# Early-phase rescheduling: transpose PSUM banks, split up-projection matmuls, and reordered ScalarE, VectorE and GpSimd work around the second batch

A Trainium2 kernel in raw Bass, reviewed for correctness before it was run.

## The reference

~~~python
import numpy as np
import jax
import jax.numpy as jnp
def _softmax(x, axis=-1):
    return jax.nn.softmax(x, axis=axis)
def _gelu(x):
    return jax.nn.gelu(x, approximate=True)
def _silu(x):
    return jax.nn.silu(x)
def _sigmoid(x):
    return jax.nn.sigmoid(x)
def _layernorm(x, axis=-1, eps=1e-05):
    m = jnp.mean(x, axis=axis, keepdims=True)
    v = jnp.var(x, axis=axis, keepdims=True)
    return (x - m) / jnp.sqrt(v + eps)
def _scatter_add(tgt, idx, src, axis=0):
    return tgt.at[idx].add(src)
def _segment_sum(src, seg, n):
    return jax.ops.segment_sum(src, seg, n)
kernel_name = 'mk_xattn_ffn_d1_seqx_r4_eeae9d'
def setup_inputs(seed: int=0):
    np.random.seed(seed)
    _w = jnp.asarray
    def _rec_inputs():
        import jax
        import jax.numpy as jnp
        _rk = jax.random.key(seed)
        x = -0.000125 + 0.9999 * jax.random.normal(jax.random.fold_in(_rk, 1), (2, 512, 1024), jnp.float32)
        _lenS = 512 - jax.random.randint(jax.random.fold_in(_rk, 7), (2,), 0, max(1, 512 // 4) + 1, jnp.int32)
        _lenS2 = 1024 - jax.random.randint(jax.random.fold_in(_rk, 8), (2,), 0, max(1, 1024 // 4) + 1, jnp.int32)
        _ctx_4096P = jax.random.normal(jax.random.fold_in(_rk, 11), (2, 16, 1024), jnp.float32)
        _ctx_4096c = jax.random.dirichlet(jax.random.fold_in(_rk, 511), 0.3 * jnp.ones((16,), jnp.float32), (2, 1024))
        _ctx_4096t = jnp.einsum('bsk,bkd->bsd', _ctx_4096c, _ctx_4096P)
        _ctx_4096t = _ctx_4096t * jax.lax.rsqrt(jnp.mean(jnp.square(_ctx_4096t)) + 1e-12) * 0.953939
        ctx_4096 = -5.72187e-05 + 0.999849 * (_ctx_4096t + 0.3 * jax.random.normal(jax.random.fold_in(_rk, 611), (2, 1024, 1024), jnp.float32))
        return (x, ctx_4096)
    x, ctx_4096 = _rec_inputs()
    def _L0_xattn_setup():
        import jax, jax.numpy as jnp
        import numpy as np
        QMIN = 0.0
        QMAX = 255.0
        def fake_quant(x, scale, zp):
            s = scale.reshape(())
            z = zp.reshape(())
            q = jnp.clip(jnp.round(x / s + z), QMIN, QMAX)
            return (q - z) * s
        key = jax.random.key(seed)
        k1, k2 = jax.random.split(key)
        B, M, K, N = (4, 512, 1024, 1024)
        x1 = jax.random.normal(k1, (B, M, K), dtype=jnp.float32)
        x2 = jax.random.normal(k2, (B, K, N), dtype=jnp.float32)
        x1_scale = jnp.full((1,), 8.0 / 255.0, dtype=jnp.float32)
        x1_zp = jnp.full((1,), 128.0, dtype=jnp.float32)
        x2_scale = jnp.full((1,), 8.0 / 255.0, dtype=jnp.float32)
        x2_zp = jnp.full((1,), 128.0, dtype=jnp.float32)
        return {'x1': x1, 'x2': x2, 'x1_scale': x1_scale, 'x1_zp': x1_zp, 'x2_scale': x2_scale, 'x2_zp': x2_zp}
    _L0_xattn_all = _L0_xattn_setup()
    _L0_xattn_in = {k: v for k, v in _L0_xattn_all.items() if k in ('x1_scale', 'x1_zp', 'x2_scale', 'x2_zp')}
    del _L0_xattn_all
    def _L0_ffn_setup():
        import jax, jax.numpy as jnp
        import numpy as np
        GROUP = 64
        def dequant_q40(w, s, out_features, in_features):
            msb = w >> 4
            lsb = (w & 15 ^ 8) - 8
            g = jnp.concatenate([msb, lsb], axis=1).reshape(-1, GROUP)
            deq = g.astype(s.dtype) * s[:, None]
            return deq.reshape(out_features, in_features)
        key = jax.random.key(seed)
        ks = jax.random.split(key, 7)
        dim, hidden = (1024, 2752)
        B, S = (2, 512)
        def packed(k, din, dout):
            return jax.random.randint(k, (din * dout // GROUP // 2, GROUP), -128, 128, dtype=jnp.int32)
        def scales(k, din, dout):
            return (jax.random.uniform(k, (din * dout // GROUP,), dtype=jnp.float32) + 0.5) * 0.01
        x = jax.random.normal(ks[0], (B, S, dim), dtype=jnp.float32)
        w1 = packed(ks[1], dim, hidden)
        s1 = scales(ks[2], dim, hidden)
        w2 = packed(ks[3], hidden, dim)
        s2 = scales(ks[4], hidden, dim)
        w3 = packed(ks[5], dim, hidden)
        s3 = scales(ks[6], dim, hidden)
        return {'x': x, 'w1': w1, 's1': s1, 'w2': w2, 's2': s2, 'w3': w3, 's3': s3}
    _L0_ffn_all = _L0_ffn_setup()
    _L0_ffn_in = {k: v for k, v in _L0_ffn_all.items() if k in ('w1', 's1', 'w2', 's2', 'w3', 's3')}
    del _L0_ffn_all
    return {'x': x, 'ctx_4096': ctx_4096, 'L0_xattn_x1_scale': _L0_xattn_in['x1_scale'], 'L0_xattn_x1_zp': _L0_xattn_in['x1_zp'], 'L0_xattn_x2_scale': _L0_xattn_in['x2_scale'], 'L0_xattn_x2_zp': _L0_xattn_in['x2_zp'], 'L0_ffn_w1': _L0_ffn_in['w1'], 'L0_ffn_s1': _L0_ffn_in['s1'], 'L0_ffn_w2': _L0_ffn_in['w2'], 'L0_ffn_s2': _L0_ffn_in['s2'], 'L0_ffn_w3': _L0_ffn_in['w3'], 'L0_ffn_s3': _L0_ffn_in['s3']}
def reference(x, ctx_4096, L0_xattn_x1_scale, L0_xattn_x1_zp, L0_xattn_x2_scale, L0_xattn_x2_zp, L0_ffn_w1, L0_ffn_s1, L0_ffn_w2, L0_ffn_s2, L0_ffn_w3, L0_ffn_s3):
    import jax
    import jax.numpy as jnp
    def _L0_xattn_ref(x1, x2, x1_scale, x1_zp, x2_scale, x2_zp):
        import jax, jax.numpy as jnp
        import numpy as np
        QMIN = 0.0
        QMAX = 255.0
        def fake_quant(x, scale, zp):
            s = scale.reshape(())
            z = zp.reshape(())
            q = jnp.clip(jnp.round(x / s + z), QMIN, QMAX)
            return (q - z) * s
        q1 = fake_quant(x1, x1_scale, x1_zp)
        q2 = fake_quant(x2, x2_scale, x2_zp)
        return jnp.matmul(q1, q2)
    def _L0_ffn_ref(x, w1, s1, w2, s2, w3, s3):
        import jax, jax.numpy as jnp
        import numpy as np
        GROUP = 64
        def dequant_q40(w, s, out_features, in_features):
            msb = w >> 4
            lsb = (w & 15 ^ 8) - 8
            g = jnp.concatenate([msb, lsb], axis=1).reshape(-1, GROUP)
            deq = g.astype(s.dtype) * s[:, None]
            return deq.reshape(out_features, in_features)
        dim = x.shape[-1]
        hidden = w1.shape[0] * w1.shape[1] * 2 // dim
        W1 = dequant_q40(w1, s1, hidden, dim)
        W3 = dequant_q40(w3, s3, hidden, dim)
        W2 = dequant_q40(w2, s2, dim, hidden)
        a = jnp.einsum('bsd,hd->bsh', x, W1)
        b = jnp.einsum('bsd,hd->bsh', x, W3)
        h = jax.nn.silu(a) * b
        return jnp.einsum('bsh,dh->bsd', h, W2)
    x = x + _L0_xattn_ref(_layernorm(x, axis=-1), ctx_4096, L0_xattn_x1_scale, L0_xattn_x1_zp, L0_xattn_x2_scale, L0_xattn_x2_zp)
    x = x + _L0_ffn_ref(_layernorm(x, axis=-1), L0_ffn_w1, L0_ffn_s1, L0_ffn_w2, L0_ffn_s2, L0_ffn_w3, L0_ffn_s3)
    return x
_drawn_inputs = setup_inputs
def setup_inputs(seed=0):
    import zlib
    import numpy as np
    out = dict(_drawn_inputs(seed))
    spreads = {}
    factors = {}
    for name, (base, spread) in spreads.items():
        noise = np.random.default_rng([zlib.crc32(name.encode()), seed]).standard_normal(out[name].shape)
        drawn = base * np.exp(spread * noise) if base else spread * noise
        out[name] = jnp.asarray(drawn.astype(out[name].dtype))
    for name, factor in factors.items():
        out[name] = (out[name] * factor).astype(out[name].dtype)
    return out
~~~

## The kernel before

This version passed the check below.

~~~python
from contextlib import ExitStack
import concourse.bass as bass
from concourse import mybir
P = 128
Q = 32
NQ = P // Q
D = 1024
ROWS = 1024
NB = 2
TT = ROWS // P
TPB = TT // NB
HALF = 512
GROUP = 64
HID = 2752
NG = HID // GROUP
SLOTS = 11
PER_Q = 10
PAIRS = 5
KC = D // P
HB = HID // Q
UB = (D // 2) // Q
EPS = 1e-5
CENTER = 128.0
ROUND = float(2 ** 23)
X_SCALE = float(2 ** 10)
W_SCALE = float(2 ** 10)
H_SHIFT = 13
ALU = mybir.AluOpType
ACT = mybir.ActivationFunctionType
F32 = mybir.dt.float32
F16 = mybir.dt.float16
BF16 = mybir.dt.bfloat16
I32 = mybir.dt.int32
AX = mybir.AxisListType
RABS = bass.bass_isa.ReduceOp.absmax
def build(nc, x, ctx_in, s_x1, z_x1, s_x2, z_x2, w1, s1, w2, s2, w3, s3, out):
    x_rows = x.rearrange("b (t p) d -> p (b t) d", p=P)
    out_rows = out.rearrange("b (t p) d -> p (b t) d", p=P)
    ctx_rows = ctx_in.rearrange("b (k p) n -> p (b k) n", p=P)
    w13_rows = [w.rearrange("(h j) c -> h (j c)", j=8) for w in (w1, w3)]
    s13_rows = [s.rearrange("(b q g) -> q b g", q=Q, g=16) for s in (s1, s3)]
    w2_pairs = w2.rearrange("(b q i) c -> q b i c", q=Q, i=NG)
    s2_pairs = s2.rearrange("(b q g) -> q b g", q=Q, g=2 * NG)
    with ExitStack() as es:
        def sb(name, shape, dt):
            return es.enter_context(nc.sbuf_tensor(name, shape, dt))
        def sem(name):
            return es.enter_context(nc.semaphore(name))
        x2 = sb("x2", [P, TT, D], F32)
        xT = sb("xT", [P, 2, KC, ROWS], F16)
        w13T = sb("w13T", [P, 2, 2, 2, KC, 256], F16)
        w2T = sb("w2T", [P, 2, 2, 2, 2, HALF], F16)
        ctxq = w2T[:, :, :, :, :, :].rearrange("p a b c d n -> p (a b c d n)").bitcast(BF16) \
            .rearrange("p (k n) -> p k n", k=KC)
        hT = sb("hT", [P, 2, 2, 2, ROWS], F16)
        raw13 = sb("raw13", [P, 2, 2, NQ, 2, GROUP], I32)
        land = sb("land", [P, 4, D], F32)
        land_more = w13T[:, 1, :, :, :, :].rearrange("p m h k n -> p (m h k n)").bitcast(F32) \
            .rearrange("p (r n) -> p r n", r=4)
        ctx_at = [land[:, r, :] for r in range(4)] + [land_more[:, r, :] for r in range(4)]
        raw2 = land[:, 0:3, :].bitcast(I32)
        raw2e = raw2[:, 0, :].rearrange("p (b c) -> p b c", c=GROUP)
        raw2o = raw2[:, 1:3, :].rearrange("p t n -> p (t n)").rearrange("p (b i c) -> p b i c", i=2, c=GROUP)
        w4 = sb("w4", [P, 2, D], I32)
        wt = sb("wt", [P, 2, D], F32)
        hbuf = sb("hbuf", [P, 2, HALF], F32)
        vbuf = sb("vbuf", [P, 2, D], F32)
        aq = [hT[:, i // 2, 1, i % 2, :].bitcast(BF16) for i in range(TPB)]
        aT = sb("aT", [P, KC, HALF], BF16)
        ccol = sb("ccol", [P, 2, HALF], F32)
        s13n = hT[:, 0, 0, :, :].rearrange("p e n -> p (e n)").bitcast(F32)[:, 0:2 * HB * 4] \
            .rearrange("p (m b g) -> p m b g", m=2, g=4)
        s13 = sb("s13", [P, 2, SLOTS, 2, NQ, 4], F32)
        s2t = sb("s2t", [P, UB, 53], F32)
        s2l = sb("s2l", [P, UB, 44], F32)
        ident = sb("ident", [P, P], F32)
        identb = sb("identb", [P, P], BF16)
        ones = sb("ones", [P, P], BF16)
        cst = sb("cst", [P, 16], F32)
        stats = sb("stats", [P, TPB, 2, 6], F32)
        mv = sb("mv", [P, TPB, 2], F32)
        rst = sb("rst", [P, TPB], F32)
        lnA = sb("lnA", [P, NB, TPB], F32)
        lnB = sb("lnB", [P, NB, TPB], F32)
        ln2A = sb("ln2A", [P, NB, TPB], F32)
        rsum = sb("rsum", [P, NB, TPB], F32)
        rterm = sb("rterm", [P, NB, TPB], F32)
        smax = sb("smax", [P, 4], F32)
        gmax = sb("gmax", [P, 4], F32)
        sinv = sb("sinv", [P, 4], F32)
        sc = sb("sc", [P, 8], F32)
        ps = es.enter_context(nc.psum_tensor("ps", [P, 8, HALF], F32))
        S1, Z1, S2, Z2, R1, R2, D1, D2, S12, CS, CB, RS, TMP = range(13)
        def c(i):
            return cst[:, i:i + 1]
        CW1, CW3, CW2, SA, SH, SO = range(6)
        def k(i):
            return sc[:, i:i + 1]
        cst_in = sem("cst_in")
        x_in = [sem(f"x_in{t}") for t in range(TT)]
        ctx_in_s = [sem(f"ctx_in{r}") for r in range(8)]
        s13_in = sem("s13_in")
        s2_in = sem("s2_in")
        raw13_in = [sem("raw1_in"), sem("raw3_in")]
        raw2_in = sem("raw2_in")
        zeroed = sem("zeroed")
        consts = sem("consts")
        s13_sorted = sem("s13_sorted")
        vchain = sem("vchain")
        cst_ok = sem("cst_ok")
        smax_ok = sem("smax_ok")
        gmax_ok = sem("gmax_ok")
        sc_ok = sem("sc_ok")
        s2_scaled = sem("s2_scaled")
        var_ok = sem("var_ok")
        std_ok = sem("std_ok")
        ln1_ok = sem("ln1_ok")
        x_scaled = sem("x_scaled")
        x_rounded = sem("x_rounded")
        rterm_ok = sem("rterm_ok")
        ctx_scaled = sem("ctx_scaled")
        ctx_whole = sem("ctx_whole")
        x_whole = sem("x_whole")
        ctx_rounded = sem("ctx_rounded")
        aT_psum = sem("aT_psum")
        aT_ok = sem("aT_ok")
        s1_done = sem("s1_done")
        ccol_ok = sem("ccol_ok")
        s1_read = sem("s1_read")
        x2_ok = sem("x2_ok")
        x_plus = sem("x_plus")
        scratch_ok = sem("scratch_ok")
        xn_ok = sem("xn_ok")
        xT_psum = sem("xT_psum")
        xT_hi = sem("xT_hi")
        xT_lo = sem("xT_lo")
        unpacked = sem("unpacked")
        weighed = sem("weighed")
        turned = sem("turned")
        w_hi = sem("w_hi")
        w_lo = sem("w_lo")
        w_lo_pool = sem("w_lo_pool")
        f1_done = sem("f1_done")
        silu_ok = sem("silu_ok")
        h_ok = sem("h_ok")
        h_hi = sem("h_hi")
        h_lo = sem("h_lo")
        f2_done = sem("f2_done")
        f2_added = sem("f2_added")
        out_done = sem("out_done")
        block = es.enter_context(nc.Block())
        def piece_up_odd(v):
            return 4 + 12 * v
        def piece_down(v):
            return 8 + 12 * v
        def piece_up_even(v):
            return 12 + 12 * v
        LAST_DOWN = 4 + 12 * PAIRS
        def s1_bank(b, h, o):
            return (5 * h + o + 2 * b) % 6
        def xT_bank(m):
            return 4 + m % 4
        @block.sync
        def _(sp):
            def load_x(t):
                sp.dma_start(x2[:, t, :], x_rows[:, t, :]).then_inc(x_in[t], 16)
            def load_up(m, first):
                for quad in range(NQ):
                    row, step, n = first
                    for e in range(2):
                        src = bass.AP(w13_rows[m].tensor, (row + Q * e) * 512 + 128 * quad,
                                      [[512, Q], [step * 512, n], [1, 128]])
                        sp.dma_start(raw13[Q * quad:Q * quad + Q, m, e, 0:n, :, :].rearrange("p a j c -> p a (j c)"),
                                     src).then_inc(raw13_in[m], 16)
            def load_down(v):
                for a in range(NQ):
                    p0 = Q * a
                    even = bass.AP(w2.tensor, (5 * a + v) * GROUP, [[NG * GROUP, Q], [Q * NG * GROUP, UB], [1, GROUP]])
                    odd = bass.AP(w2.tensor, (5 * a + 21 + v) * GROUP,
                                  [[NG * GROUP, Q], [Q * NG * GROUP, UB], [1, 2 * GROUP]])
                    sp.dma_start(raw2e[p0:p0 + Q], even).then_inc(raw2_in, 16)
                    sp.dma_start(raw2o[p0:p0 + Q].rearrange("p b i c -> p b (i c)"), odd).then_inc(raw2_in, 16)
            def load_ctx(n):
                if n >= KC:
                    sp.wait_ge(ctx_rounded, n - KC + 1)
                sp.dma_start(ctx_at[n % KC], ctx_rows[:, n, :]).then_inc(ctx_in_s[n % KC], 16)
            for t in range(TPB):
                load_x(t)
            for i, a in enumerate((s_x1, z_x1, s_x2, z_x2)):
                sp.dma_start(cst[:, i:i + 1], a.partition_broadcast(P)).then_inc(cst_in, 16)
            for n in range(KC):
                load_ctx(n)
            for m in range(2):
                for a in range(NQ):
                    sp.dma_start(s13n[Q * a:Q * a + Q, m, :, :], s13_rows[m][:, :, 4 * a:4 * a + 4]).then_inc(s13_in, 16)
            load_up(0, (0, PER_Q * GROUP, NQ))
            load_up(1, (0, PER_Q * GROUP, NQ))
            for t in range(TPB, TT):
                load_x(t)
            for a in range(NQ):
                sp.dma_start(s2t[Q * a:Q * a + Q, :, :], s2_pairs[:, :, PER_Q * a:PER_Q * a + 53]).then_inc(s2_in, 16)
            for a in range(3):
                sp.dma_start(s2l[Q * a:Q * a + Q, :, :], s2_pairs[:, :, 40 + a:84 + a]).then_inc(s2_in, 16)
            for n in range(KC, 2 * KC):
                load_ctx(n)
            for m in range(2):
                sp.wait_ge(unpacked, 2 * m + 2)
                load_up(m, (GROUP, PER_Q * GROUP, NQ))
            sp.wait_ge(ctx_rounded, 2 * KC)
            load_down(0)
            with sp.Fori(1, PAIRS) as v:
                for m in range(2):
                    sp.wait_ge(unpacked, 12 * v - 8 + 2 * m + 2)
                    load_up(m, (2 * v * GROUP, PER_Q * GROUP, NQ))
                sp.wait_ge(unpacked, 12 * v)
                load_down(v)
                for m in range(2):
                    sp.wait_ge(unpacked, 12 * v + 2 * m + 2)
                    load_up(m, ((2 * v + 1) * GROUP, PER_Q * GROUP, NQ))
            for m in range(2):
                sp.wait_ge(unpacked, piece_up_odd(PAIRS - 1) + 2 * m + 2)
                load_up(m, (PAIRS * 2 * NQ * GROUP, GROUP, 3))
            sp.wait_ge(unpacked, piece_down(PAIRS - 1) + 4)
            for a in range(3):
                p0 = Q * a
                for row, dst in (((40 + a) // 2, raw2e[p0:p0 + Q]), ((40 + a + NG) // 2, raw2o[p0:p0 + Q, :, 0, :])):
                    sp.dma_start(dst, w2_pairs[:, :, row, :]).then_inc(raw2_in, 16)
            for t in range(TT):
                sp.wait_ge(f2_added, 16 * PAIRS + 2 * t + 2)
                sp.dma_start(out_rows[:, t, :], x2[:, t, :]).then_inc(out_done, 16)
            sp.wait_ge(out_done, 16 * TT)
        @block.gpsimd
        def _(pool):
            nc.gpsimd.memset(ident[:, :], 0.0).then_inc(zeroed, 1)
            nc.gpsimd.memset(identb[:, :], 0.0).then_inc(zeroed, 1)
            nc.gpsimd.memset(s13[:, :, SLOTS - 1, :, :, :], 0.0).then_inc(zeroed, 1)
            nc.gpsimd.memset(ones[:, :], 1.0).then_inc(consts, 1)
            pool.wait_ge(zeroed, 3)
            for t in (ident, identb):
                nc.gpsimd.affine_select(out=t[:, :], in_=t[:, :], compare_op=ALU.not_equal, fill=1.0, base=0,
                                        pattern=[[-1, P]], channel_multiplier=1).then_inc(consts, 1)
            pool.wait_ge(smax_ok, 2)
            nc.gpsimd.partition_all_reduce(gmax[:, 0:2], smax[:, 0:2], P, RABS).then_inc(gmax_ok, 1)
            def up_lo(first, sp_, m):
                for nib in range(2):
                    part = w13T[:, sp_, m, :, 4 * nib:4 * nib + 4, :].rearrange("p h k n -> p h (k n)")
                    pool.wait_ge(w_hi, first + nib + 1)
                    nc.gpsimd.tensor_tensor(part[:, 1, :], wt[:, nib, :], part[:, 0, :],
                                            ALU.subtract).then_inc(w_lo_pool, 1)
            def add_column_term(b, h):
                pool.wait_ge(ccol_ok, 2 * b + h + 1)
                for i in range(TPB):
                    pool.wait_ge(s1_read, 8 * b + 4 * h + i + 1)
                    cols = x2[:, TPB * b + i, HALF * h:HALF * h + HALF]
                    nc.gpsimd.tensor_tensor(cols, cols, ccol[:, h, :], ALU.add).then_inc(x2_ok, 1)
            add_column_term(0, 0)
            add_column_term(0, 1)
            up_lo(0, 0, 0)
            up_lo(2, 0, 1)
            up_lo(4, 1, 0)
            add_column_term(1, 0)
            add_column_term(1, 1)
            up_lo(6, 1, 1)
            pool.wait_ge(smax_ok, 3)
            nc.gpsimd.partition_all_reduce(gmax[:, 2:3], smax[:, 2:3], P, RABS).then_inc(gmax_ok, 1)
        @block.scalar
        def _(act):
            def std(n):
                if n == 0:
                    act.wait_ge(scratch_ok, 1)
                act.wait_ge(var_ok, n + 1)
                nc.scalar.activation(rst[:, :], mv[:, :, 1], ACT.Sqrt).then_inc(std_ok, 1)
            def scale_x(b):
                act.wait_ge(ln1_ok, b + 1)
                for i in range(TPB):
                    n = TPB * b + i
                    if n >= 2:
                        act.wait_ge(x_rounded, n - 1)
                    nc.scalar.activation(vbuf[:, n % 2, :], x2[:, n, :], ACT.Relu, scale=lnA[:, b, i:i + 1],
                                         bias=lnB[:, b, i:i + 1]).then_inc(x_scaled, 1)
            def scale_ctx(first, last):
                for n in range(first, last):
                    act.wait_ge(ctx_in_s[n % KC], 16 * (n // KC + 1))
                    nc.scalar.activation(ctx_at[n % KC], ctx_at[n % KC], ACT.Relu, scale=c(R2),
                                         bias=c(Z2)).then_inc(ctx_scaled, 1)
            def copy_aT(b, i):
                n = TPB * b + i
                act.wait_ge(aT_psum, n + 1)
                nc.scalar.copy(aT[:, :, P * i:P * i + P],
                               ps[:, 6 + n % 2, :].bitcast(BF16).rearrange("p (k t) -> p k t", k=KC)).then_inc(aT_ok, 1)
            def add_row_terms(b):
                act.wait_ge(rterm_ok, b + 1)
                for i in range(TPB):
                    n = TPB * b + i
                    nc.scalar.activation(x2[:, n, :], x2[:, n, :], ACT.Identity,
                                         bias=rterm[:, b, i:i + 1]).then_inc(x_plus, 1)
            def col_sum(b, h):
                act.wait_ge(s1_done, 10 * b + 5 * h + 1)
                if b:
                    act.wait_ge(x2_ok, 4 * (2 * b + h - 1))
                nc.scalar.activation(ccol[:, h, :], ps[:, s1_bank(b, h, 0), :], ACT.Identity, scale=c(CS),
                                     bias=c(CB)).then_inc(ccol_ok, 1)
            def turn_x_hi(b):
                for j in range(2 * TPB):
                    n = 2 * TPB * b + j
                    tt, cc = TPB * b + j // 2, 4 * (j % 2)
                    act.wait_ge(xT_psum, n + 1)
                    nc.scalar.copy(xT[:, 0, cc:cc + 4, P * tt:P * tt + P],
                                   ps[:, xT_bank(j), :].rearrange("p (k t) -> p k t", k=4)).then_inc(xT_hi, 1)
            def up_hi(first, sp_, m):
                for nib in range(2):
                    act.wait_ge(turned, first + nib + 1)
                    nc.scalar.copy(w13T[:, sp_, m, 0, 4 * nib:4 * nib + 4, :].rearrange("p k n -> p (k n)"),
                                   wt[:, nib, :]).then_inc(w_hi, 1)
            def down_hi(first, sp_, np_):
                for par in range(2):
                    act.wait_ge(turned, first + par + 1)
                    nc.scalar.copy(w2T[0:np_, sp_, 0, :, par, :],
                                   wt[0:np_, par, :].rearrange("p (e n) -> p e n", e=2)).then_inc(w_hi, 1)
            def silu(pos, e, sp_, th):
                act.wait_ge(f1_done, pos + 1)
                nc.scalar.activation(hbuf[:, e, :], ps[:, 2 * e, :], ACT.Silu, scale=k(SA)).then_inc(silu_ok, 1)
                act.wait_ge(h_ok, pos + 1)
                nc.scalar.copy(hT[:, 0, sp_, e, HALF * th:HALF * th + HALF], hbuf[:, e, :]).then_inc(h_hi, 1)
            act.wait_ge(consts, 1)
            nc.scalar.activation(rst[:, 0:1], ones[:, 0:1], ACT.Sqrt).then_inc(scratch_ok, 1)
            std(0)
            scale_x(0)
            scale_ctx(0, 2)
            for i in range(TPB):
                copy_aT(0, i)
            scale_ctx(2, KC)
            add_row_terms(0)
            col_sum(0, 0)
            up_hi(0, 0, 0)
            col_sum(0, 1)
            std(1)
            turn_x_hi(0)
            scale_ctx(KC, KC + 4)
            up_hi(2, 0, 1)
            std(2)
            scale_x(1)
            scale_ctx(KC + 4, 2 * KC)
            for i in range(TPB):
                copy_aT(1, i)
            act.wait_ge(sc_ok, 1)
            silu(0, 0, 0, 0)
            add_row_terms(1)
            silu(1, 1, 0, 0)
            up_hi(4, 1, 0)
            col_sum(1, 0)
            col_sum(1, 1)
            up_hi(6, 1, 1)
            std(3)
            turn_x_hi(1)
            silu(2, 0, 1, 0)
            silu(3, 1, 1, 0)
            act.wait_ge(s1_done, 20)
            down_hi(8, 0, P)
            silu(4, 0, 0, 1)
            down_hi(10, 1, P)
            silu(5, 1, 0, 1)
            act.wait_ge(f1_done, 6)
            up_hi(12, 0, 0)
            silu(6, 0, 1, 1)
            up_hi(14, 0, 1)
            silu(7, 1, 1, 1)
            with act.Fori(1, PAIRS) as v:
                act.wait_ge(f1_done, 8 * v)
                up_hi(piece_up_odd(v), 1, 0)
                silu(8 * v, 0, 0, 0)
                up_hi(piece_up_odd(v) + 2, 1, 1)
                silu(8 * v + 1, 1, 0, 0)
                act.wait_ge(f2_done, 16 * v)
                down_hi(piece_down(v), 0, P)
                silu(8 * v + 2, 0, 0, 1)
                down_hi(piece_down(v) + 2, 1, P)
                silu(8 * v + 3, 1, 0, 1)
                act.wait_ge(f1_done, 8 * v + 4)
                up_hi(piece_up_even(v), 0, 0)
                silu(8 * v + 4, 0, 1, 0)
                up_hi(piece_up_even(v) + 2, 0, 1)
                silu(8 * v + 5, 1, 1, 0)
                silu(8 * v + 6, 0, 1, 1)
                silu(8 * v + 7, 1, 1, 1)
            act.wait_ge(f2_done, 16 * PAIRS)
            down_hi(LAST_DOWN, 0, 3 * Q)
            for g in range(4):
                silu(8 * PAIRS + g, g % 2, 0, g // 2)
        @block.vector
        def _(dve):
            links = [0]
            def link(ins):
                links[0] += 1
                ins.then_inc(vchain, 1)
                dve.wait_ge(vchain, links[0])
            def mean_var(b, again):
                for i in range(TPB):
                    t = TPB * b + i
                    if again:
                        dve.wait_ge(x2_ok, 8 * b + 4 + i + 1)
                    else:
                        dve.wait_ge(x_in[t], 16)
                    for h in range(2):
                        ins = nc.vector.bn_stats(stats[:, i, h, :], x2[:, t, HALF * h:HALF * h + HALF])
                    link(ins)
                    ins = nc.vector.bn_aggr(mv[:, i, :], stats[:, i, :, :].rearrange("p h s -> p (h s)"))
                link(ins)
                nc.vector.tensor_scalar_add(mv[:, :, 1], mv[:, :, 1], EPS).then_inc(var_ok, 1)
            def norm_for_quant(b):
                dve.wait_ge(std_ok, 2 * b + 1)
                link(nc.vector.reciprocal(rst[:, :], rst[:, :]))
                link(nc.vector.tensor_scalar(lnA[:, b, :], rst[:, :], c(R1), None, ALU.mult))
                link(nc.vector.tensor_tensor(lnB[:, b, :], mv[:, :, 0], lnA[:, b, :], ALU.mult))
                nc.vector.tensor_scalar(lnB[:, b, :], lnB[:, b, :], -1.0, c(Z1), ALU.mult, ALU.add).then_inc(ln1_ok, 1)
            def round_x(b):
                for i in range(TPB):
                    n = TPB * b + i
                    dve.wait_ge(x_scaled, n + 1)
                    nc.vector.tensor_scalar(vbuf[:, n % 2, :], vbuf[:, n % 2, :], 255.0, ROUND,
                                            ALU.min, ALU.add).then_inc(x_whole, 1)
                    if b:
                        dve.wait_ge(aT_psum, i + 1)
                    dve.wait_ge(x_whole, n + 1)
                    nc.vector.tensor_scalar(aq[i], vbuf[:, n % 2, :], ROUND + CENTER, None,
                                            ALU.subtract, ALU.add,
                                            accum_out=rsum[:, b, i:i + 1]).then_inc(x_rounded, 1)
            def round_ctx(first, last):
                if first == KC:
                    dve.wait_ge(s1_done, 10)
                for n in range(first, last):
                    dve.wait_ge(ctx_scaled, n + 1)
                    nc.vector.tensor_scalar(ctxq[:, n % KC, :], ctx_at[n % KC], ROUND, ROUND + CENTER,
                                            ALU.add, ALU.subtract).then_inc(ctx_whole, 1)
                    dve.wait_ge(ctx_whole, n + 1)
                    nc.vector.tensor_scalar(ctxq[:, n % KC, :], ctxq[:, n % KC, :], 255.0 - CENTER, None,
                                            ALU.min).then_inc(ctx_rounded, 1)
            def row_terms(b):
                dve.wait_ge(x_rounded, TPB * (b + 1))
                nc.vector.tensor_scalar(rterm[:, b, :], rsum[:, b, :], c(RS), None, ALU.mult).then_inc(rterm_ok, 1)
            def residual_half(b, h):
                for i in range(TPB):
                    dve.wait_ge(x_plus, TPB * b + i + 1)
                    dve.wait_ge(s1_done, 10 * b + 5 * h + i + 2)
                    cols = x2[:, TPB * b + i, HALF * h:HALF * h + HALF]
                    nc.vector.scalar_tensor_tensor(cols, ps[:, s1_bank(b, h, i + 1), :], c(S12), cols,
                                                   ALU.mult, ALU.add).then_inc(s1_read, 1)
            def norm_and_turn(b):
                dve.wait_ge(std_ok, 2 * b + 2)
                link(nc.vector.reciprocal(rst[:, :], rst[:, :]))
                link(nc.vector.tensor_scalar(ln2A[:, b, :], rst[:, :], X_SCALE, None, ALU.mult))
                for i in range(TPB + 1):
                    n = TPB * b + i
                    if i < TPB:
                        if i >= 2:
                            dve.wait_ge(xT_psum, 2 * (n - 1))
                        nc.vector.tensor_scalar(vbuf[:, n % 2, :].rearrange("p (f a r) -> p a f r", f=8, a=NQ),
                                                x2[:, n, :].rearrange("p (a f r) -> p a f r", a=NQ, f=8), mv[:, i, 0:1],
                                                ln2A[:, b, i:i + 1], ALU.subtract, ALU.mult).then_inc(xn_ok, 1)
                    if i:
                        for j in range(2):
                            tt, cc = n - 1, 4 * j
                            dve.wait_ge(xT_hi, 2 * tt + j + 1)
                            nc.vector.tensor_tensor(xT[:, 1, cc:cc + 4, P * tt:P * tt + P],
                                                    ps[:, xT_bank(2 * tt + j), :].rearrange("p (k t) -> p k t", k=4),
                                                    xT[:, 0, cc:cc + 4, P * tt:P * tt + P],
                                                    ALU.subtract).then_inc(xT_lo, 1)
            def unpack(dst, src, nib):
                if nib == 0:
                    ins = nc.vector.tensor_scalar(dst, src, 4, None, ALU.arith_shift_right)
                else:
                    ins = nc.vector.tensor_scalar(dst, src, 28, 28, ALU.logical_shift_left, ALU.arith_shift_right)
                return ins
            def up_weights(first, s, sp_, m, loads, own_low=True):
                dve.wait_ge(raw13_in[m], loads)
                for nib in range(2):
                    if not own_low and first:
                        dve.wait_ge(turned, first + nib - 1)
                    unpack(w4[:, nib, :], raw13[:, m, :, :, :, :].rearrange("p e a j c -> p (e a j c)"),
                           nib).then_inc(unpacked, 1)
                for nib in range(2):
                    dve.wait_ge(unpacked, first + nib + 1)
                    v4 = w4[:, nib, :].rearrange("p (g c) -> p g c", c=GROUP)
                    sv = s13[:, m, bass.ds(s, 1), :, :, :].rearrange("p s e a (j n) -> p (s e a j) n", n=2)[:, :, nib:nib + 1]
                    nc.vector.tensor_tensor(v4.bitcast(F32), v4, sv.to_broadcast([P, 16, GROUP]),
                                            ALU.mult).then_inc(weighed, 1)
                for nib in range(2):
                    dve.wait_ge(weighed, first + nib + 1)
                    if not own_low and first:
                        dve.wait_ge(w_lo_pool, first + nib - 1)
                    src = w4[:, nib, :].bitcast(F32).rearrange("p (b f r) -> p f b r", b=8, f=4)
                    nc.vector.transpose(wt[:, nib, :].rearrange("p (f b r) -> p f b r", f=4, b=8),
                                        src).then_inc(turned, 1)
                if own_low:
                    for nib in range(2):
                        dve.wait_ge(w_hi, first + nib + 1)
                        nc.vector.tensor_tensor(
                            w13T[:, sp_, m, 1, 4 * nib:4 * nib + 4, :].rearrange("p k n -> p (k n)"), wt[:, nib, :],
                            w13T[:, sp_, m, 0, 4 * nib:4 * nib + 4, :].rearrange("p k n -> p (k n)"),
                            ALU.subtract).then_inc(w_lo, 1)
            def down_rest(first, sp_, np_, scale_of):
                for par in range(2):
                    dve.wait_ge(unpacked, first + par + 1)
                    v4 = w4[0:np_, par, :].rearrange("p (b c) -> p b c", c=GROUP)
                    nc.vector.tensor_tensor(v4.bitcast(F32), v4, scale_of(par).to_broadcast([np_, UB, GROUP]),
                                            ALU.mult).then_inc(weighed, 1)
                for par in range(2):
                    dve.wait_ge(weighed, first + par + 1)
                    src = w4[0:np_, par, :].bitcast(F32).rearrange("p (b e r) -> p e b r", b=UB, e=2)
                    nc.vector.transpose(wt[0:np_, par, :].rearrange("p (e b r) -> p e b r", e=2, b=UB),
                                        src).then_inc(turned, 1)
                for par in range(2):
                    dve.wait_ge(w_hi, first + par + 1)
                    nc.vector.tensor_tensor(
                        w2T[0:np_, sp_, 1, :, par, :], wt[0:np_, par, :].rearrange("p (e n) -> p e n", e=2),
                        w2T[0:np_, sp_, 0, :, par, :], ALU.subtract).then_inc(w_lo, 1)
            def down_weights(first, v, sp_):
                dve.wait_ge(raw2_in, 128 * v + 128)
                if sp_ == 0:
                    src = ((raw2e[:, :, :], 0), (raw2o[:, :, 0, :], 1))
                else:
                    src = ((raw2e[:, :, :], 1), (raw2o[:, :, 1, :], 0))
                for par, (packed, nib) in enumerate(src):
                    unpack(w4[:, par, :].rearrange("p (b c) -> p b c", c=GROUP), packed, nib).then_inc(unpacked, 1)
                down_rest(first, sp_, P, lambda par: s2t[:, :, bass.ds(2 * v + (NG * par + sp_), 1)])
            def hidden(pos, e, sp_, th):
                dve.wait_ge(silu_ok, pos + 1)
                nc.vector.scalar_tensor_tensor(hbuf[:, e, :], ps[:, 2 * e + 1, :], k(SH), hbuf[:, e, :],
                                               ALU.mult, ALU.mult).then_inc(h_ok, 1)
                dve.wait_ge(h_hi, pos + 1)
                cols = slice(HALF * th, HALF * th + HALF)
                nc.vector.tensor_tensor(hT[:, 1, sp_, e, cols], hbuf[:, e, :], hT[:, 0, sp_, e, cols],
                                        ALU.subtract).then_inc(h_lo, 1)
            def add_down(base):
                for j in range(16):
                    dve.wait_ge(f2_done, base + j + 1)
                    dst = x2[:, j // 2, j % 2:D:2]
                    nc.vector.scalar_tensor_tensor(dst, ps[:, 4 + j % 4, :], k(SO), dst,
                                                   ALU.mult, ALU.add).then_inc(f2_added, 1)
            def powers(lo, hi):
                g, r = gmax[:, lo:hi], sinv[:, lo:hi]
                link(nc.vector.tensor_scalar(g, g, float(2.0 ** -40), None, ALU.max))
                link(nc.vector.tensor_scalar(g.bitcast(I32), g.bitcast(I32), 0x7F800000, None, ALU.bitwise_and))
                link(nc.vector.reciprocal(r, g))
                link(nc.vector.tensor_scalar(sc[:, CW1 + lo:CW1 + hi], r, W_SCALE, None, ALU.mult))
            def down_scales():
                dve.wait_ge(s2_in, 112)
                link(nc.vector.memset(smax[:, 3:4], 0.0))
                nc.vector.tensor_reduce(smax[:, 2:3], s2t[:, :, :].rearrange("p b g -> p (b g)"), AX.X,
                                        ALU.max, apply_absolute_value=True)
                link(nc.vector.tensor_reduce(smax[0:3 * Q, 3:4], s2l[0:3 * Q, :, :].rearrange("p b g -> p (b g)"),
                                             AX.X, ALU.max, apply_absolute_value=True))
                nc.vector.tensor_tensor(smax[:, 2:3], smax[:, 2:3], smax[:, 3:4], ALU.max).then_inc(smax_ok, 1)
                dve.wait_ge(gmax_ok, 2)
                powers(2, 3)
                nc.vector.tensor_scalar(s2t[:, :, :], s2t[:, :, :], k(CW2), None, ALU.mult)
                nc.vector.tensor_scalar(s2l[0:3 * Q, :, :], s2l[0:3 * Q, :, :], sc[0:3 * Q, CW2:CW2 + 1], None,
                                        ALU.mult)
                nc.vector.tensor_scalar(k(SO), k(SO), gmax[:, 2:3], float(2 ** H_SHIFT) / W_SCALE,
                                        ALU.mult, ALU.mult).then_inc(s2_scaled, 1)
            mean_var(0, False)
            dve.wait_ge(cst_in, 64)
            link(nc.vector.reciprocal(c(R1), c(S1)))
            link(nc.vector.reciprocal(c(R2), c(S2)))
            link(nc.vector.tensor_scalar(c(D1), c(Z1), -1.0, CENTER, ALU.mult, ALU.add))
            link(nc.vector.tensor_scalar(c(D2), c(Z2), -1.0, CENTER, ALU.mult, ALU.add))
            link(nc.vector.tensor_tensor(c(S12), c(S1), c(S2), ALU.mult))
            link(nc.vector.tensor_tensor(c(CS), c(S12), c(D1), ALU.mult))
            link(nc.vector.tensor_tensor(c(RS), c(S12), c(D2), ALU.mult))
            nc.vector.tensor_scalar(c(CB), c(RS), c(D1), float(D), ALU.mult, ALU.mult).then_inc(cst_ok, 1)
            norm_for_quant(0)
            round_x(0)
            row_terms(0)
            round_ctx(0, 6)
            dve.wait_ge(s13_in, 128)
            for m in range(2):
                nc.vector.tensor_reduce(smax[:, m:m + 1], s13n[:, m, :, :].rearrange("p b g -> p (b g)"), AX.X,
                                        ALU.max, apply_absolute_value=True).then_inc(smax_ok, 1)
            round_ctx(6, KC)
            dve.wait_ge(gmax_ok, 1)
            powers(0, 2)
            nc.vector.tensor_scalar(k(SA), gmax[:, 0:1], 1.0 / (X_SCALE * W_SCALE), None, ALU.mult)
            nc.vector.tensor_scalar(k(SH), sinv[:, 0:1], 1.0 / (X_SCALE * W_SCALE * 2 ** H_SHIFT), None, ALU.mult)
            nc.vector.tensor_tensor(k(SO), gmax[:, 0:1], gmax[:, 1:2], ALU.mult).then_inc(sc_ok, 1)
            for m in range(2):
                nc.vector.tensor_scalar(
                    s13[:, m, 0:2 * PAIRS, :, :, :].rearrange("p s e a g -> p a (s e) g"),
                    s13n[:, m, 0:80, :].rearrange("p (a s) g -> p a s g", a=NQ), k(CW1 + m), None,
                    ALU.mult).then_inc(s13_sorted, 1)
                dve.wait_ge(zeroed, 3)
                nc.vector.tensor_scalar(
                    s13[:, m, 2 * PAIRS, :, 0:3, :].rearrange("p e a g -> p a e g"),
                    s13n[:, m, 80:86, :].rearrange("p (a e) g -> p a e g", a=3), k(CW1 + m), None,
                    ALU.mult).then_inc(s13_sorted, 1)
            residual_half(0, 0)
            dve.wait_ge(s13_sorted, 4)
            up_weights(0, 0, 0, 0, 128, False)
            residual_half(0, 1)
            mean_var(0, True)
            norm_and_turn(0)
            up_weights(2, 0, 0, 1, 128, False)
            mean_var(1, False)
            norm_for_quant(1)
            round_x(1)
            row_terms(1)
            round_ctx(KC, KC + 3)
            hidden(0, 0, 0, 0)
            round_ctx(KC + 3, KC + 6)
            hidden(1, 1, 0, 0)
            round_ctx(KC + 6, 2 * KC)
            up_weights(4, 1, 1, 0, 256, False)
            residual_half(1, 0)
            residual_half(1, 1)
            up_weights(6, 1, 1, 1, 256, False)
            mean_var(1, True)
            norm_and_turn(1)
            hidden(2, 0, 1, 0)
            hidden(3, 1, 1, 0)
            down_scales()
            dve.wait_ge(s2_scaled, 1)
            dve.wait_ge(w_lo_pool, 8)
            down_weights(8, 0, 0)
            hidden(4, 0, 0, 1)
            down_weights(10, 0, 1)
            hidden(5, 1, 0, 1)
            up_weights(12, 2, 0, 0, 384)
            hidden(6, 0, 1, 1)
            up_weights(14, 2, 0, 1, 384)
            hidden(7, 1, 1, 1)
            add_down(0)
            with dve.Fori(1, PAIRS) as v:
                up_weights(piece_up_odd(v), 2 * v + 1, 1, 0, 256 * v + 256)
                hidden(8 * v, 0, 0, 0)
                up_weights(piece_up_odd(v) + 2, 2 * v + 1, 1, 1, 256 * v + 256)
                hidden(8 * v + 1, 1, 0, 0)
                down_weights(piece_down(v), v, 0)
                hidden(8 * v + 2, 0, 0, 1)
                down_weights(piece_down(v) + 2, v, 1)
                hidden(8 * v + 3, 1, 0, 1)
                up_weights(piece_up_even(v), 2 * v + 2, 0, 0, 256 * v + 384)
                hidden(8 * v + 4, 0, 1, 0)
                up_weights(piece_up_even(v) + 2, 2 * v + 2, 0, 1, 256 * v + 384)
                hidden(8 * v + 5, 1, 1, 0)
                hidden(8 * v + 6, 0, 1, 1)
                hidden(8 * v + 7, 1, 1, 1)
                add_down(16 * v)
            dve.wait_ge(raw2_in, 128 * PAIRS + 96)
            for par, src in enumerate((raw2e, raw2o[:, :, 0, :])):
                for a in range(3):
                    nib = (40 + a + NG * par) % 2
                    p0 = Q * a
                    ins = unpack(w4[p0:p0 + Q, par, :].rearrange("p (b c) -> p b c", c=GROUP), src[p0:p0 + Q], nib)
                ins.then_inc(unpacked, 1)
            down_rest(LAST_DOWN, 0, 3 * Q, lambda par: s2l[0:3 * Q, :, NG * par:NG * par + 1])
            for g in range(4):
                hidden(8 * PAIRS + g, g % 2, 0, g // 2)
            add_down(16 * PAIRS)
        @block.tensor
        def _(pe):
            def turn_a(b):
                for i in range(TPB):
                    n = TPB * b + i
                    pe.wait_ge(x_rounded, n + 1)
                    if i >= 2:
                        pe.wait_ge(aT_ok, n - 1)
                    elif b:
                        pe.wait_ge(xT_lo, 2 * TPB * b)
                    bank = ps[:, 6 + n % 2, :].bitcast(BF16)
                    for kk in range(KC):
                        ins = nc.tensor.transpose(bank[:, P * kk:P * kk + P], aq[i][:, P * kk:P * kk + P],
                                                  identb[:, :])
                    ins.then_inc(aT_psum, 1)
            def product_tile(b, h, o, kk):
                w = ones[:, :] if o == 0 else aT[:, kk, P * (o - 1):P * o]
                return nc.tensor.matmul(ps[:, s1_bank(b, h, o), :], w, ctxq[:, kk, HALF * h:HALF * h + HALF],
                                        start=(kk == 0), stop=(kk == KC - 1))
            def product(b):
                pe.wait_ge(aT_ok, TPB * (b + 1))
                if b:
                    pe.wait_ge(h_ok, 2)
                for kk in range(KC):
                    pe.wait_ge(ctx_rounded, KC * b + kk + 1)
                    for o in range(5):
                        ins = product_tile(b, 0, o, kk)
                        if kk == KC - 1:
                            ins.then_inc(s1_done, 1)
                for o in range(5):
                    if o == 1:
                        pe.wait_ge(ccol_ok, 2 * b + 1)
                    if o >= 2:
                        pe.wait_ge(s1_read, 8 * b + o - 1)
                    for kk in range(KC):
                        ins = product_tile(b, 1, o, kk)
                    ins.then_inc(s1_done, 1)
            def turn_x(b):
                for i in range(TPB):
                    n = TPB * b + i
                    pe.wait_ge(xn_ok, n + 1)
                    for j in range(2):
                        m = 2 * n + j
                        if i == 1:
                            pe.wait_ge(aT_ok, TPB * (b + 1))
                        elif i:
                            pe.wait_ge(xT_lo, m - 3)
                        for f in range(4):
                            at = P * (4 * (f // 2) + 2 * j + f % 2)
                            ins = nc.tensor.transpose(ps[:, xT_bank(m), P * f:P * f + P], vbuf[:, n % 2, at:at + P],
                                                      ident[:, :])
                        ins.then_inc(xT_psum, 1)
            def up(e, sp_, th, second_ready=0):
                for m in range(2):
                    if m and second_ready:
                        pe.wait_ge(w_lo_pool, second_ready)
                    for kk in range(KC):
                        for wp, xp in ((0, 0), (0, 1), (1, 0)):
                            ins = nc.tensor.matmul(ps[:, 2 * e + m, :], w13T[:, sp_, m, wp, kk, P * e:P * e + P],
                                                   xT[:, xp, kk, HALF * th:HALF * th + HALF],
                                                   start=(kk == 0 and wp == 0 and xp == 0), stop=(kk == KC - 1 and wp == 1))
                ins.then_inc(f1_done, 1)
            def down_part(j, sp_, first, last):
                t, par = j // 2, j % 2
                for e in range(2):
                    for hp, wp in ((0, 0), (0, 1), (1, 0)):
                        ins = nc.tensor.matmul(ps[:, 4 + j % 4, :], hT[:, hp, sp_, e, P * t:P * t + P],
                                               w2T[:, sp_, wp, e, par, :],
                                               start=(first and e == 0 and hp == 0 and wp == 0),
                                               stop=(last and e == 1 and hp == 1))
                return ins
            def down(base, f1_base, w_ready):
                pe.wait_ge(w_lo, w_ready - 8)
                pe.wait_ge(h_lo, f1_base - 1)
                for j in range(4):
                    down_part(j, 0, True, False)
                pe.wait_ge(h_lo, f1_base)
                for j in range(4):
                    down_part(j, 1, False, True).then_inc(f2_done, 1)
                for j in range(4, 16):
                    pe.wait_ge(f2_added, base + j - 3)
                    down_part(j, 0, True, False)
                    down_part(j, 1, False, True).then_inc(f2_done, 1)
            pe.wait_ge(consts, 3)
            turn_a(0)
            product(0)
            turn_x(0)
            pe.wait_ge(xT_lo, 2 * TPB)
            pe.wait_ge(s1_read, 8)
            pe.wait_ge(w_lo_pool, 2)
            up(0, 0, 0, 4)
            turn_a(1)
            up(1, 0, 0)
            product(1)
            pe.wait_ge(s1_read, 12)
            pe.wait_ge(ccol_ok, 4)
            pe.wait_ge(w_lo_pool, 6)
            up(0, 1, 0, 8)
            turn_x(1)
            pe.wait_ge(s1_read, 16)
            up(1, 1, 0)
            pe.wait_ge(xT_lo, 4 * TPB)
            for g in range(4):
                pe.wait_ge(h_ok, 4 + g - 1)
                up(g % 2, g // 2, 1)
            down(0, 8, piece_down(0) + 4)
            with pe.Fori(1, PAIRS) as v:
                pe.wait_ge(w_lo, 12 * v - 4)
                for g in range(8):
                    if g == 4:
                        pe.wait_ge(w_lo, 12 * v)
                    pe.wait_ge(h_ok, 8 * v + g - 1)
                    up(g % 2, g // 4, (g // 2) % 2)
                pe.wait_ge(f2_added, 16 * v)
                down(16 * v, 8 * v + 8, 12 * v + 12)
            pe.wait_ge(w_lo, LAST_DOWN - 8)
            for g in range(4):
                pe.wait_ge(h_ok, 8 * PAIRS + g - 1)
                up(g % 2, 0, g // 2)
            pe.wait_ge(w_lo, LAST_DOWN - 6)
            for j in range(16):
                pe.wait_ge(f2_added, 16 * PAIRS + j - 3)
                if j % 8 == 0:
                    pe.wait_ge(h_lo, 8 * PAIRS + 2 + j // 4)
                down_part(j, 0, True, True).then_inc(f2_done, 1)
_INS = ["x", "ctx_4096", "L0_xattn_x1_scale", "L0_xattn_x1_zp", "L0_xattn_x2_scale", "L0_xattn_x2_zp",
        "L0_ffn_w1", "L0_ffn_s1", "L0_ffn_w2", "L0_ffn_s2", "L0_ffn_w3", "L0_ffn_s3"]
def kernel(**inputs):
    import numpy as np
    import concourse.bacc as bacc
    from concourse.bass_utils import run_bass_kernel_spmd
    nc = bacc.Bacc("TRN2", target_bir_lowering=False, num_devices=1)
    arrays, args = {}, []
    for name in _INS:
        a = np.ascontiguousarray(inputs[name])
        arrays[f"in_{name}"] = a
        args.append(nc.dram_tensor(f"in_{name}", a.shape, mybir.dt.from_np(a.dtype), kind="ExternalInput").ap())
    out = nc.dram_tensor("out_0", (2, 512, 1024), F32, kind="ExternalOutput").ap()
    build(nc, *args, out)
    r = run_bass_kernel_spmd(nc, [arrays], core_ids=[0])
    return r.results[0]["out_0"]
~~~

## The change

The change tightens the stretch where the second batch's quantised product overlaps the first up-projection pieces. Each of the four activation-transpose tiles gets its own PSUM bank (4 to 7), so TensorE no longer waits for evacuation between tiles. `up` is split into `up_one`, so both gate halves run while the second weight matrix is still being prepared. The context rounding, SiLU, second weight split and column-term work are reordered so that each engine reaches what TensorE needs sooner.

~~~diff
--- before.py
+++ after.py
@@ -258,10 +258,10 @@
             up_lo(0, 0, 0)
             up_lo(2, 0, 1)
             up_lo(4, 1, 0)
             add_column_term(1, 0)
+            up_lo(6, 1, 1)
             add_column_term(1, 1)
-            up_lo(6, 1, 1)
             pool.wait_ge(smax_ok, 3)
             nc.gpsimd.partition_all_reduce(gmax[:, 2:3], smax[:, 2:3], P, RABS).then_inc(gmax_ok, 1)
         @block.scalar
         def _(act):
@@ -286,9 +286,9 @@
             def copy_aT(b, i):
                 n = TPB * b + i
                 act.wait_ge(aT_psum, n + 1)
                 nc.scalar.copy(aT[:, :, P * i:P * i + P],
-                               ps[:, 6 + n % 2, :].bitcast(BF16).rearrange("p (k t) -> p k t", k=KC)).then_inc(aT_ok, 1)
+                               ps[:, 4 + i, :].bitcast(BF16).rearrange("p (k t) -> p k t", k=KC)).then_inc(aT_ok, 1)
             def add_row_terms(b):
                 act.wait_ge(rterm_ok, b + 1)
                 for i in range(TPB):
                     n = TPB * b + i
@@ -339,15 +339,16 @@
             scale_ctx(KC, KC + 4)
             up_hi(2, 0, 1)
             std(2)
             scale_x(1)
-            scale_ctx(KC + 4, 2 * KC)
+            scale_ctx(KC + 4, KC + 6)
+            act.wait_ge(sc_ok, 1)
+            silu(0, 0, 0, 0)
             for i in range(TPB):
                 copy_aT(1, i)
-            act.wait_ge(sc_ok, 1)
-            silu(0, 0, 0, 0)
+            silu(1, 1, 0, 0)
+            scale_ctx(KC + 6, 2 * KC)
             add_row_terms(1)
-            silu(1, 1, 0, 0)
             up_hi(4, 1, 0)
             col_sum(1, 0)
             col_sum(1, 1)
             up_hi(6, 1, 1)
@@ -602,17 +603,17 @@
             mean_var(1, False)
             norm_for_quant(1)
             round_x(1)
             row_terms(1)
-            round_ctx(KC, KC + 3)
             hidden(0, 0, 0, 0)
-            round_ctx(KC + 3, KC + 6)
+            round_ctx(KC, KC + 4)
             hidden(1, 1, 0, 0)
+            round_ctx(KC + 4, KC + 6)
             round_ctx(KC + 6, 2 * KC)
             up_weights(4, 1, 1, 0, 256, False)
             residual_half(1, 0)
+            up_weights(6, 1, 1, 1, 256, False)
             residual_half(1, 1)
-            up_weights(6, 1, 1, 1, 256, False)
             mean_var(1, True)
             norm_and_turn(1)
             hidden(2, 0, 1, 0)
             hidden(3, 1, 1, 0)
@@ -657,16 +658,14 @@
             add_down(16 * PAIRS)
         @block.tensor
         def _(pe):
             def turn_a(b):
+                if b:
+                    pe.wait_ge(xT_lo, 2 * TPB * b)
                 for i in range(TPB):
                     n = TPB * b + i
                     pe.wait_ge(x_rounded, n + 1)
-                    if i >= 2:
-                        pe.wait_ge(aT_ok, n - 1)
-                    elif b:
-                        pe.wait_ge(xT_lo, 2 * TPB * b)
-                    bank = ps[:, 6 + n % 2, :].bitcast(BF16)
+                    bank = ps[:, 4 + i, :].bitcast(BF16)
                     for kk in range(KC):
                         ins = nc.tensor.transpose(bank[:, P * kk:P * kk + P], aq[i][:, P * kk:P * kk + P],
                                                   identb[:, :])
                     ins.then_inc(aT_psum, 1)
@@ -697,27 +696,25 @@
                     n = TPB * b + i
                     pe.wait_ge(xn_ok, n + 1)
                     for j in range(2):
                         m = 2 * n + j
-                        if i == 1:
-                            pe.wait_ge(aT_ok, TPB * (b + 1))
-                        elif i:
+                        if i >= 2:
                             pe.wait_ge(xT_lo, m - 3)
                         for f in range(4):
                             at = P * (4 * (f // 2) + 2 * j + f % 2)
                             ins = nc.tensor.transpose(ps[:, xT_bank(m), P * f:P * f + P], vbuf[:, n % 2, at:at + P],
                                                       ident[:, :])
                         ins.then_inc(xT_psum, 1)
-            def up(e, sp_, th, second_ready=0):
-                for m in range(2):
-                    if m and second_ready:
-                        pe.wait_ge(w_lo_pool, second_ready)
-                    for kk in range(KC):
-                        for wp, xp in ((0, 0), (0, 1), (1, 0)):
-                            ins = nc.tensor.matmul(ps[:, 2 * e + m, :], w13T[:, sp_, m, wp, kk, P * e:P * e + P],
-                                                   xT[:, xp, kk, HALF * th:HALF * th + HALF],
-                                                   start=(kk == 0 and wp == 0 and xp == 0), stop=(kk == KC - 1 and wp == 1))
-                ins.then_inc(f1_done, 1)
+            def up_one(e, m, sp_, th):
+                for kk in range(KC):
+                    for wp, xp in ((0, 0), (0, 1), (1, 0)):
+                        ins = nc.tensor.matmul(ps[:, 2 * e + m, :], w13T[:, sp_, m, wp, kk, P * e:P * e + P],
+                                               xT[:, xp, kk, HALF * th:HALF * th + HALF],
+                                               start=(kk == 0 and wp == 0 and xp == 0), stop=(kk == KC - 1 and wp == 1))
+                return ins
+            def up(e, sp_, th):
+                up_one(e, 0, sp_, th)
+                up_one(e, 1, sp_, th).then_inc(f1_done, 1)
             def down_part(j, sp_, first, last):
                 t, par = j // 2, j % 2
                 for e in range(2):
                     for hp, wp in ((0, 0), (0, 1), (1, 0)):
@@ -744,19 +741,26 @@
             turn_x(0)
             pe.wait_ge(xT_lo, 2 * TPB)
             pe.wait_ge(s1_read, 8)
             pe.wait_ge(w_lo_pool, 2)
-            up(0, 0, 0, 4)
+            up_one(0, 0, 0, 0)
+            up_one(1, 0, 0, 0)
+            pe.wait_ge(w_lo_pool, 4)
+            for e in range(2):
+                up_one(e, 1, 0, 0).then_inc(f1_done, 1)
             turn_a(1)
-            up(1, 0, 0)
             product(1)
             pe.wait_ge(s1_read, 12)
+            pe.wait_ge(w_lo_pool, 6)
+            up_one(0, 0, 1, 0)
+            pe.wait_ge(s1_read, 13)
+            up_one(1, 0, 1, 0)
             pe.wait_ge(ccol_ok, 4)
-            pe.wait_ge(w_lo_pool, 6)
-            up(0, 1, 0, 8)
+            pe.wait_ge(w_lo_pool, 8)
+            up_one(0, 1, 1, 0).then_inc(f1_done, 1)
             turn_x(1)
-            pe.wait_ge(s1_read, 16)
-            up(1, 1, 0)
+            pe.wait_ge(s1_read, 14)
+            up_one(1, 1, 1, 0).then_inc(f1_done, 1)
             pe.wait_ge(xT_lo, 4 * TPB)
             for g in range(4):
                 pe.wait_ge(h_ok, 4 + g - 1)
                 up(g % 2, g // 2, 1)
~~~

## The check

The check is the build for the chip, then a run in the instruction-level simulator with its race detector on. The run must end, and the outputs must be finite and agree with the reference within bounds. The ways it can end:

A. it passes
B. a data race: two accesses to the same memory (SBUF, PSUM or DRAM) that nothing orders, a PSUM bank conflict among them
C. a semaphore race: a wait that different increments can meet, or an increment or clear that is not ordered with a wait and can change what the wait sees
D. deadlock or hang: instructions wait on each other for ever, whether the build finds the cycle, the simulator stops, or the run times out
E. NaN or inf turns up in an output or on the way
F. wrong values: finite, but they differ from the reference by more than the check allows
G. a read of memory that was never written or still holds another tile's data, or an access out of bounds
H. the build refuses the kernel: no space, an operand or instruction that the hardware rules do not allow, or a check of the builder such as low-precision accumulation
I. the chip stops the program with an error

## The review, before the run

**PSUM banks 4–7, now shared by three users.** `turn_a` writes `ps[:, 4 + i, :]` and `copy_aT` reads the same index after `aT_psum >= n+1`.
- The product uses banks 0,1,2,3,4 then 5,0,1,2,3 for b=0, and 2,3,4,5,0 then 1,2,3,4,5 for b=1.
- Banks 4 and 5 are therefore overwritten by the product. `product` opens with `pe.wait_ge(aT_ok, TPB * (b + 1))`, so all four evacuations are complete first.
- `turn_a(1)` waits `xT_lo` 8. The last VectorE read of each transposed x tile follows the ScalarE read, so banks 4–7 are free.

**Removed wait in `turn_x`.** The `aT_ok` wait at `i == 1` is gone, but `product(b)` already made the same wait on the same engine.
- Tiles with `i < 2` use banks 4–7 once each. For b=1, banks 4 and 5 were last read at `s1_read` 15 and 16.
- `xn_ok` 5 follows `mean_var(1, True)`, which waits `x2_ok` 13–16, which wait `s1_read` 13–16.
- For b=0, bank 5 is read by `col_sum(0, 1)`. The chain `ccol_ok` 2, `x2_ok`, `xn_ok` covers it.
- For `i >= 2`, `xT_lo >= m-3` names exactly the earlier tile in that bank (m=12 waits 9, which is m=8).

**Split up-projection, banks 0–3.**
- First pair: `s1_read` 8 frees banks 0–3. `w_lo_pool` 2 covers m=0 and 4 covers m=1. `f1_done` 1 and 2 follow the last matmul of each e.
- `product(1)` waits `h_ok` 2. This follows SiLU's reads of banks 0 and 2 and `hidden`'s reads of banks 1 and 3.
- Second pair: bank 0 needs `s1_read` 12, bank 2 needs 13, bank 1 needs `ccol_ok` 4, bank 3 needs 14. Each number matches `s1_bank(1, h, o)`.
- `f1_done` 3 is e=0 and 4 is e=1, as `silu(2, 0, 1, 0)` and `silu(3, 1, 1, 0)` expect. The total before the loop is still 8.
- Each `up_one` is one start-to-stop group in its own bank.

**Cycles among the reordered engines.**
- ScalarE runs `silu(0)` before `copy_aT(1, ·)`. It needs `f1_done` 1, which TensorE gives before `turn_a(1)`. It also needs `h_ok` 1, and VectorE's `hidden(0)` now sits directly after `row_terms(1)`, which needs only the finished `scale_x(1)`.
- `round_ctx(KC, KC + 4)` uses chunks scaled much earlier. `hidden(1)` needs `silu(1)`, which needs `aT_psum` 8, which needs `x_rounded` 8, already given.
- Chunks 14 and 15 are scaled after `silu(1)` and rounded after `hidden(1)`. There is no backward edge.
- `up_weights(6)` waits `w_lo_pool` 5 and 6, from `up_lo(4)`, from `up_hi(4)`, which precedes both column sums.
- GpSimd's `up_lo(6)` waits `w_hi` 7 and 8. ScalarE gives these after `col_sum(1, 1)`, which needs only `s1_done` 16 and `x2_ok` 8. Nothing there needs the delayed `add_column_term(1, 1)`.
- `residual_half(1, 1)` needs `s1_done` 17–20. TensorE reaches these after `s1_read` 11, from the earlier half.

**Shared SBUF.**
- `land_more` aliases `w13T[:, 1]`. `up_hi(4)` waits `turned` 5, which VectorE issues after all 16 context chunks are rounded.
- `aT` is rewritten after `aT_psum` 5, which follows `product(0)`.
- `aq` lies in the sp=1 part of `hT`, while `silu(0)` and `silu(1)` write sp=0. The `s13n` alias there was consumed before `hidden(0)`.
- `wt` and `w4` are guarded by the unchanged `turned` and `w_lo_pool` waits.
- `hbuf[0]` is rewritten by `silu(2)` after `silu(1)` waited `h_ok` 2, the order used before.
- `add_column_term(1, 0)` and `residual_half(1, 1)` touch different column halves of `x2`.
- `round_ctx` still waits `s1_done` 10 at its first new chunk.

**Counts and numerics.** `x2_ok` and `w_lo_pool` each come from GpSimd alone, with unchanged totals. SP's `unpacked` and `ctx_rounded` thresholds still fit. The same arithmetic runs in the same accumulation order. No call still passes `second_ready`.

The least trusted place is the reuse of banks 4 and 5 across `turn_a`, `product` and `turn_x`, where ordering rests on transitive waits.

A 0.90, B 0.04, C 0.01, D 0.03, E 0.003, F 0.01, G 0.003, H 0.003, I 0.001

Forecast: A

## The result

The version passed the check.

## Which parts matter

Each of these was run through the same check:

- the change without its part at lines 290 to 349 (from `ps[:, 6 + n % 2, :].bitcast(BF16).rearrange("p (k t) -> p k t", k=KC))`) of the kernel before: failed with a data race ("PsumBankConflict: PSUM bank conflict (core 0): PE WRITE(ps) and the earlier Activation READ(ps) both use PSUM bank 6, partitions 0-31, and nothing orders them: the earlier instruction is Activation instruction #9 and engine PE is only synchronized with Activation instructions through #5. Two engines may not access one 2048-byte PSUM bank within the same 32-partition quadrant at the same time, reads included and whether or not their bytes overlap (here partitions 0-127 on Activation and 0-127 on PE): the bank is one single-ported RAM per partition and the")
- the change without its part at lines 664 to 703 (from `if i >= 2:`) of the kernel before: read memory that it had not written, or went out of bounds ("RuntimeError: Attempt to read data for psum tensor ps (id: 1) accessed memory that's uninitialized")
- the change without its part at lines 710 to 758 (from `def up(e, sp_, th, second_ready=0):`) of the kernel before: passed the check

## Why

**Bank index of the activation transpose.** `turn_a` on TensorE writes `bank = ps[:, 4 + i, :].bitcast(BF16)`. `copy_aT` on ScalarE reads `ps[:, 4 + i, :]` after `act.wait_ge(aT_psum, n + 1)`. The two indices must change together, and two runs decide this.

- With the ScalarE part left out, the copy keeps `6 + n % 2` while TensorE writes 4 to 7. The detector reported a bank 6 conflict against Activation instruction #9, with TensorE synchronized only through #5.
- Counting ScalarE work from one gives the first Sqrt 1, `std(0)` 2, `scale_x(0)` 3 to 6, `scale_ctx(0, 2)` 7 and 8, and `copy_aT(0, 0)` 9.
- Tile i=2 goes to bank 6 after `x_rounded` 3, which follows `x_scaled` 3, instruction 5. Both reported numbers fit.
- With the `turn_a` and `turn_x` part left out, tile 0 lands in bank 6 while ScalarE reads bank 4. The run stopped on an uninitialized PSUM read.

**Dropped waits around those banks.** Four tiles in four banks need no evacuation wait between tiles. Banks 4 and 5 are also product banks. `pe.wait_ge(aT_ok, TPB * (b + 1))` in `product` holds every product matmul until all four copies are done. `turn_x` follows `product` on the same engine, so its old `aT_ok` wait at `i == 1` repeated one already made. Dropping the wait in `product` as well would, in the first batch, leave a product matmul's write of bank 4 unordered with the copy that reads it, and its reads of `aT` unordered with the copies that write it (not run).

**`turn_x(1)` over product banks 4 and 5.** Their last readers are `residual_half(1, 1)` tiles 2 and 3, giving `s1_read` 15 and 16. TensorE now waits only for 14 before the last `up_one`. Banks 4 and 5 rest on `xn_ok` 5, which VectorE issues after all of `residual_half(1, 1)`.

**Split up-projection.** For b=1 the second-half tiles sit in banks 1, 2, 3, 4, 5. Bank 0 is the last first-half tile.

- The waits match: `s1_read` 12 for bank 0, 13 for bank 2, `ccol_ok` 4 for bank 1 and 14 for bank 3.
- The 14 is not the only cover for bank 3: `turn_x(1)` runs before that `up_one` and waits `xn_ok` 5, which follows all of `residual_half(1, 1)`.
- Each `up_one` runs one complete group in its own bank, and `f1_done` reaches 2 and then 4, as before.
- Without this part the kernel still passed, so the split is not needed for correctness.

**Order between engines.** ScalarE scales context chunks 14 and 15 after `silu(1, 1, 0, 0)`, which waits `h_ok` 2. VectorE rounds them with `round_ctx(KC + 6, 2 * KC)` after `hidden(1, 1, 0, 0)`, which gives `h_ok` 2. If `hidden(1)` stood after that rounding, VectorE would wait for `ctx_scaled` 15 while ScalarE waited for `h_ok` 2, a deadlock (not run).

**Moved weight split.** GpSimd's `up_lo(6, 1, 1)` needs `w_hi` 7 and 8. ScalarE gives these after `col_sum(1, 1)` and VectorE's `turned` 7 and 8. Neither needs the delayed `add_column_term(1, 1)`.

**Not settled.** No run isolates the GpSimd reorder, the VectorE reorder, or the ScalarE reorder apart from the copy's bank. The run that removed the ScalarE part failed in the first batch, before the reordered lines. The `turn_x` wait was not tested apart from `turn_a`. No run shows whether the change is faster.

## On a chip

The Trainium skill's ScalarE activation page gives Sqrt a loose error budget, and here Sqrt feeds a rounding quantiser, so a few elements near a rounding edge could land one step away on a chip. Nothing shown measures that, nor whether the new order saves time.

## The review in hindsight

The forecast was right. The first step carried it: "`turn_a` writes `ps[:, 4 + i, :]` and `copy_aT` reads the same index after `aT_psum >= n+1`." The two failing runs are what happens when either half of that pair is left behind, one as a bank conflict and the other as an uninitialized read.

The second useful step treated the dropped `aT_ok` wait as redundant only after finding the same wait in `product` on the same engine. The third mapped each `s1_read` number to a bank through `s1_bank(1, h, o)`.

The review named reuse of banks 4 and 5 through transitive waits as least trusted. The passing run and the reading agree that this holds, while the removal runs that failed both broke the index pairing. No real flaw in the argument shows. The GpSimd and VectorE reorders it cleared by reading were not tested alone.

## What to carry to other kernels

When a PSUM tile moves to another bank, change the producer's index and the consumer's index together. The runs here gave a bank conflict when the reader kept the old index and an uninitialized read when the writer did. Before accepting a removed wait, look for the same or a stronger wait earlier on the same engine, and list every other user of the bank. The Trainium skill's PSUM page makes the bank and 32-partition quadrant the unit to guard, reads included, so check by bank rather than by address.
